# A change to a kernel

A Trainium2 kernel in raw Bass. Each change is traced through the code before it is run; then its result is given, and at the end why.

## The inputs

From the reference program:

~~~python
kernel_name = 'mk_conv_seq_d4_conv_nchw512_r2_53d69e'
~~~

The reference program's inputs, by name, type and shape:

~~~text
x: float32 [8, 256, 32, 32]
L0_conv_concepts: float32 [128, 32]
L0_conv_w_theta: float32 [32, 256]
L0_conv_w_phi: float32 [32, 256]
L0_conv_w_g: float32 [32, 256]
L0_conv_w_o: float32 [256, 32]
L0_conv_gamma_sa: float32 []
L0_conv_gamma_moca: float32 []
L1_conv_conv_w: float32 [10, 256]
L1_conv_conv_b: float32 [10]
L1_conv_lin1_w: float32 [40, 10]
L1_conv_lin2_w: float32 [10, 40]
L1_conv_gamma: float32 [1]
L2_conv_gn_scale: float32 [256]
L2_conv_gn_bias: float32 [256]
L2_conv_w_qkv: float32 [768, 256]
L2_conv_b_qkv: float32 [768]
L2_conv_w_proj: float32 [256, 256]
L2_conv_b_proj: float32 [256]
L3_conv_norm_w: float32 [256]
L3_conv_norm_b: float32 [256]
L3_conv_qkv_w: float32 [768, 256]
L3_conv_qkv_b: float32 [768]
L3_conv_proj_w: float32 [256, 256]
L3_conv_proj_b: float32 [256]
~~~

## The kernel

This version passes the check below. Parts that the changes do not touch are left out, as marked.

~~~python
from contextlib import ExitStack
import concourse.bass as bass
from concourse import mybir
B, C, N, P = 8, 256, 1024, 128
CT = C // P
HALF = 512
MT = N // P
D = 32
# ... lines 9 to 15 stand in the diff
NORM_PARTS = 4
NHEAD = C // D
EPS = 1e-5
QK_COLS = CT * 2 * 2 * P
V_COLS = CT * C
# ... lines 21 to 35 stand in the diff
    def leave(self, turns):
        assert self.k == self.per
        self.base, self.k = self.start + turns * self.per, 0
def wait(eng, sem, value):
    if isinstance(value, int) and value <= 0:
        return
    eng.wait_ge(sem, value)
def wait_apart(eng, sem, value, passed):
    if isinstance(value, int) and value <= 0:
        return
    eng.wait_ge(sem, value)
    if not isinstance(value, int):
        eng.sem_inc(passed, 1)
DVE_COST = {"v": 7, "post": 6, "stats": 25, "gn": 6, "qk": 15, "max": 6}
def window_jobs(post=False, prep=False, nxt=True, gn=False):
    jobs = [[] for _ in range(STEPS)]
# ... lines 52 to 63 left out
    if nxt:
        tiles = [("max", h, t, half) for h in range(H) for t in range(MT) for half in range(2)]
        load = [sum(DVE_COST[j[0]] for j in step) + 9 * (s % MT in range(1, 1 + NORM_PARTS))
                for s, step in enumerate(jobs)]
        steps = range(2, STEPS - 1)
# ... lines 69 to 76 left out
def program(nc, x, w_l0, w_o, concepts, concepts_t, gammas, conv_w, conv_wt, conv_b, lin1_t, lin2_t,
            qk_pack, v_pack, p_pack, w3_pack, b3_row, p3_pack, consts, out):
    f32, f32r = mybir.dt.float32, mybir.dt.float32r
    ALU, ACT, AX = mybir.AluOpType, mybir.ActivationFunctionType, mybir.AxisListType
    x_d = x.rearrange("b (t p) n -> b p t n", p=P)
    out_d = out.rearrange("b (t p) n -> b p t n", p=P)
    ctx = ExitStack()
    with ctx:
        def sb(name, shape, dt=f32):
            return ctx.enter_context(nc.sbuf_tensor(name, shape, dt))
        def sem(name):
            return ctx.enter_context(nc.semaphore(name))
        X = sb("X", [P, B, CT, N])
        QS = [sb(f"QS{i}", [3 * D + 2, H, N], f32r) for i in range(2)]
        KS = [sb(f"KS{i}", [3 * D + 2, H, N], f32r) for i in range(2)]
        HI = sb("HI", [P, 2, N], f32r)
        LO = sb("LO", [P, 2, N], f32r)
        VT = [sb(f"VT{i}", [P, MT, P]) for i in range(2)]
        PR = sb("PR", [P, 4, 2 * HALF])
        ACC = sb("ACC", [P, 2, 2 * HALF])
        OHU = [sb(f"OHU{i}", [P, 2, HALF]) for i in range(2)]
        OH = [[OHU[i][:, h, :] for h in range(2)] for i in range(2)]
        RC = sb("RC", [P, HALF])
# ... lines 100 to 103 left out
        ONES = sb("ONES", [P, P])
        XIN, XRES, XN = X[:, 0], X[:, 1], X[:, 2]
        WREG = X[:, 3].rearrange("p t n -> p (t n)")
        WREG2 = X[:, 4].rearrange("p t n -> p (t n)")
        WREG3 = X[:, 6].rearrange("p t n -> p (t n)")
# ... lines 109 to 113 left out
        WV_ALL = WREG[:, 1152:1152 + V_COLS + C]
        WV = WV_ALL[:, 0:V_COLS].rearrange("p (t c) -> p t c", t=CT)
        BV = WV_ALL[:, V_COLS:V_COLS + C]
        WP_ALL = WREG2[:, 0:P_COLS + CT]
        WP = WP_ALL[:, 0:P_COLS].rearrange("p (t c) -> p t c", t=CT)
        BP = WP_ALL[:, P_COLS:P_COLS + CT]
        P3_ALL = WREG2[:, 1024:1024 + P_COLS + 3 * CT]
        WP3 = P3_ALL[:, 0:P_COLS].rearrange("p (t c) -> p t c", t=CT)
        BP3 = P3_ALL[:, P_COLS:P_COLS + CT]
        GNS3 = P3_ALL[:, P_COLS + CT:P_COLS + 2 * CT]
# ... lines 124 to 130 stand in the diff
        VC = [HI[:, 1, C * n:C * n + C].bitcast(f32) for n in range(4)]
        S3 = [sb(f"S3{n}", [P, NHEAD, NHEAD]) for n in range(2)]
        M3 = sb("M3", [P, NHEAD])
        R3 = sb("R3", [P, 2, NHEAD])
        O3 = [LO[:, 1, C * n:C * n + C].bitcast(f32) for n in range(2)]
# ... lines 136 to 147 left out
        CST = sb("CST", [P, 3 * P + H])
        IDENT, GROUP, BLOCK, BMASK = (CST[:, 0:P], CST[:, P:2 * P], CST[:, 2 * P:3 * P], CST[:, 3 * P:3 * P + H])
        WL0 = sb("WL0", [P, CT, 3 * D])
        WO = sb("WO", [P, H, C])
# ... lines 152 to 154 left out
        CW = sb("CW", [P, C])
        CW3 = sb("CW3", [P, C])
# ... lines 157 to 164 left out
        E = PR[:, 0:2, :].rearrange("p a (j q) -> p (a j) q", q=P)
        PT = PR[:, 2:4, :].rearrange("p a (j q) -> p (a j) q", q=HALF)
# ... lines 167 to 174 left out
        NRM = PR[:, 0, :]
        NRI = PR[:, 1, :]
        PRB = PR[:, 2, :]
        PSM = sb("PSM", [P, 2])
        POOLED = sb("POOLED", [P, 1])
        PM = sb("PM", [P, H])
# ... lines 181 to 190 stand in the diff
        scaled = sem("scaled")
        ring_full = sem("ring_full")
        ring_free = sem("ring_free")
        dve_step = sem("dve_step")
        stage_ready = sem("stage_ready")
# ... lines 196 to 198 left out
        rows_in = sem("rows_in")
        st_full = sem("st_full")
        exp_done = sem("exp_done")
        pool_used = sem("pool_used")
        av_done = sem("av_done")
# ... lines 204 to 208 left out
        pe_ready = sem("pe_ready")
# ... lines 210 to 221 left out
        passed = sem("passed")
        y_out = sem("y_out")
        w3_in = sem("w3_in")
        qkv3 = sem("qkv3")
        copied3 = sem("copied3")
        k_used3 = sem("k_used3")
        s_ready3 = sem("s_ready3")
        e_done3 = sem("e_done3")
        p_ready3 = sem("p_ready3")
        pv_done3 = sem("pv_done3")
# ... lines 232 to 234 left out
        block = ctx.enter_context(nc.Block())
        def iteration(i, window, tallies, turns=None):
            u = 2 * i + 2
            last = isinstance(i, int) and i == B - 1
            first = isinstance(i, int) and i == 0
            window(u, 0, window_jobs(post=not first, prep=not last, gn=not last), i)
# ... lines 241 to 244 left out
            for t in range(MT):
                slot(b, t)
        @block.sync
        def _(sp):
            def load(dst, src, s):
# ... lines 250 to 256 stand in the diff
                        load(QS[par][D * j:D * j + D, h, :].bitcast(f32), q[rows, 0, :].bitcast(f32), stk[h])
                        load(KS[par][D * j:D * j + D, h, :].bitcast(f32), k[rows, 1, :].bitcast(f32), stk[h])
            def rows(u, par):
                for h in range(H):
                    wait(sp, negmax_ready, H * u + h + 1)
                    for r, src in ((3 * D, NMH), (3 * D + 1, NML)):
                        load(QS[par][r:r + 1, h, :].rearrange("o (p t) -> o p t", t=MT).bitcast(f32),
                             src[:, h, :].bitcast(f32), rows_in)
            load(CST[:, :], consts, w_in)
            load(WL0[:, :, :], w_l0.rearrange("(t p) o -> p t o", p=P), w_in)
            for b in range(H):
                load(X[:, b], x_d[b], x_in[0])
            load(GAM[:, :], gammas.broadcast_to([P, 3]), w_in)
            load(CON[:, :], concepts, w_in)
            sp.wait_ge(zeroed, 1)
            load(CWT[:, :, 0:K], conv_wt.rearrange("(t p) o -> p t o", p=P), w_in)
            load(L2T[:, 0:K], lin2_t, w_in)
            for j in range(H):
                load(WO[D * j:D * j + D, j, :], w_o, w_in)
                load(CONT[D * j:D * j + D, j, :], concepts_t, w_in)
                load(CW[D * j:D * j + K, :], conv_w, w_in)
                load(CB[D * j:D * j + K, :], conv_b, w_in)
                load(L1T[D * j:D * j + K, :], lin1_t, w_in)
            for b in range(H, B):
                load(X[:, b], x_d[b], x_in[1])
# ... lines 282 to 285 left out
            for g in range(2):
                sp.wait_ge(x_final, g + 1)
                for b in range(H * g, H * g + H):
                    load(out_d[b], X[:, b], x_out)
            sp.wait_ge(x_out, 16 * B)
            load(XIN, out_d[0], xin_in)
            load(WQK_ALL, qk_pack, wqk_in)
            load(WV_ALL, v_pack, wv_in)
            stacks(2, 0)
# ... lines 295 to 301 stand in the diff
                first, last = isinstance(i, int) and i == 0, isinstance(i, int) and i == B - 1
                if not last:
                    wait_apart(sp, xn_ready, CT * (i + 1), passed)
                    load(XIN, out_d[i + 1] if isinstance(i, int) else out_d[bass.ds(i + 1, 1)][0], xin_in)
                stacks(u + 1, 1)
                if not first:
                    wait_apart(sp, y_ready, i, passed)
                    load(out_d[i - 1] if isinstance(i, int) else out_d[bass.ds(i - 1, 1)][0], XRES, y_out)
# ... lines 310 to 312 left out
                wait_apart(sp, y_out, 16 * i, passed)
                load(XRES, out_d[i] if isinstance(i, int) else out_d[bass.ds(i, 1)][0], xres_in)
# ... lines 315 to 317 left out
            with sp.Fori(1, B - 1) as i:
                sp_iteration(i)
            sp_iteration(B - 1)
            sp.wait_ge(xn_ready, CT * B)
            load(XIN, out_d[0], xin_in)
            sp.wait_ge(y_ready, B)
            load(out_d[B - 1], XRES, y_out)
            sp.wait_ge(y_out, 16 * B)
            load(XRES, out_d[0], xres_in)
            def sp_batch(b):
                wait_apart(sp, xn_ready, CT * (B + b + 1), passed)
                load(XIN, out_d[b + 1] if isinstance(b, int) else out_d[bass.ds(b + 1, 1)][0], xin_in)
            def sp_store(b):
                wait_apart(sp, y_ready, B + b + 1, passed)
                load(out_d[b] if isinstance(b, int) else out_d[bass.ds(b, 1)][0], XRES, y_out)
                wait_apart(sp, y_out, 16 * (B + b + 1), passed)
# ... lines 334 to 341 stand in the diff
            sp.wait_ge(y_out, 16 * 2 * B)
        @block.tensor
        def _(pe):
            ring = Tally()
# ... lines 346 to 352 stand in the diff
            def qk_l0(g, which, half):
                dst = bank()
                for t in range(CT):
                    for j in range(H):
                        last = mm(dst[D * j:D * j + D, :], WL0[:, t, D * which:D * which + D],
                                  X[:, H * g + j, t, HALF * half:HALF * half + HALF],
                                  start=(t == 0), stop=(t == CT - 1))
                last.then_inc(ring_full, 1)
            def v_l0(g, part):
                dst = bank()
                for m in range(4):
                    mt = 4 * part + m
                    for j in range(H):
                        for t in range(CT):
                            last = mm(dst[:, P * m + D * j:P * m + D * j + D],
                                      X[:, H * g + j, t, P * mt:P * mt + P], WL0[:, t, 2 * D:3 * D],
                                      start=(t == 0), stop=(t == CT - 1))
                last.then_inc(ring_full, 1)
            def max_scores(u, par, h, t, half):
                if t == 0 and half == 0:
# ... lines 373 to 395 stand in the diff
                              start=(mt == 0), stop=(mt == MT - 1))
                if mt in POOL_TILES:
                    last.then_inc(av_done, 1)
            def sums(u, s):
                half, mt = s // MT, s % MT
                if mt not in POOL_TILES:
                    for h in range(H):
                        last = mm(SUM[D * h:D * h + D, :], ONES[:, 0:D],
                                  PR[:, (2 * s + h // 2) % 4, HALF * (h % 2):HALF * (h % 2) + HALF],
                                  start=(mt == FIRST_SUMMED), stop=False)
                    last.then_inc(av_done, 1)
                if mt == MT - 1:
                    wait(pe, pool_used, 2 * POOL_SUMS * (2 * u + half + 1))
                    for h in range(H):
                        last = mm(SUM[D * h:D * h + D, :], ONES[:, 0:D],
                                  ACC[:, h // 2, HALF * (h % 2):HALF * (h % 2) + HALF], start=False, stop=True)
                    last.then_inc(half_done, 1)
            def v_product(u, part, batch, unit):
                dst = bank()
                if part == 0:
                    pe.wait_ge(wv_in, 16)
                for m in range(4):
                    mt = 4 * part + m
                    for t in range(CT):
                        last = mm(dst[:, P * m:P * m + P], XN[:, t, P * mt:P * mt + P],
                                  WV[:, t, P * unit:P * unit + P], start=(t == 0), stop=(t == CT - 1))
                last.then_inc(ring_full, 1)
            def qk_product(which, half, batch, unit):
                dst = bank()
# ... lines 425 to 431 left out
            def group_sums(k, batch):
                dst = bank()
                wait(pe, gn_ready, 2 * batch + k + 1)
                mm(dst[:, 0:CT], GROUP, MV[:, :, 0] if k == 0 else S2[:, :],
                   start=True, stop=True).then_inc(ring_full, 1)
            def output_product(o, half, batch):
                dst = bank()
# ... lines 439 to 441 left out
                for t in range(CT):
                    last = mm(dst, WP[:, t, P * o:P * o + P], OH[t][half],
                              start=(t == 0), stop=(t == CT - 1))
                last.then_inc(ring_full, 1)
            def window(u, par, jobs, i, trail=True):
                def run(todo):
                    for job in todo:
                        if job[0] == "max":
                            max_scores(u + 1, 1 - par, *job[1:])
                        elif job[0] == "v" and i is None:
                            v_l0(1, job[1])
                        elif job[0] == "v":
                            v_product(u + 1, job[1], i + par, 1 - par)
                        elif job[0] == "qk":
                            qk_product(*job[1:], i + 1, par)
                        elif job[0] == "gn":
                            group_sums(job[1], i + 1)
# ... lines 459 to 472 stand in the diff
                    elif trail:
                        sums(u - 1, STEPS - 1)
                    run(jobs[s][3:])
            pe.wait_ge(scaled, 1)
# ... lines 477 to 492 left out
            values(1, 1, STEPS - 1)
            sums(1, STEPS - 1)
            pe.wait_ge(norm_done, 4 * NORM_PARTS)
            for g in range(2):
                pe.wait_ge(pe_ready, pe_need.add())
                for half in range(2):
                    cols = slice(HALF * half, HALF * half + HALF)
# ... lines 500 to 509 left out
                    pe.wait_ge(pe_ready, pe_need.add())
                    for n in range(4):
                        dst = bank()
# ... lines 513 to 516 left out
                    dst = bank()
# ... lines 518 to 520 left out
                pe.wait_ge(pe_ready, pe_need.add())
# ... lines 522 to 527 left out
                for half in range(2):
                    cols = slice(HALF * half, HALF * half + HALF)
                    dst = bank()
# ... lines 531 to 535 left out
                pe.wait_ge(pe_ready, pe_need.add())
# ... lines 537 to 539 left out
                pe.wait_ge(pe_ready, pe_need.add())
                mm(bank()[0:4 * K, 0:H], L1T[:, :], PM[:, :], start=True, stop=True).then_inc(ring_full, 1)
                all_read()
                dst = bank()
                for j in range(H):
                    last = mm(dst[D * j:D * j + D, 0:1], L2T[:, :], HID[:, j:j + 1], start=True, stop=True)
                last.then_inc(ring_full, 1)
                pe.wait_ge(pe_ready, pe_need.add())
                for j in range(H):
                    for t in range(CT):
                        for half in range(2):
                            mm(bank(), CW3[D * j:D * j + D, P * t:P * t + P],
                               PRB[D * j:D * j + D, HALF * half:HALF * half + HALF],
# ... lines 553 to 562 left out
                    for half in range(2):
                        max_scores(2, 0, h, t, half)
            for which in range(2):
                for half in range(2):
                    qk_product(which, half, 0, 1)
# ... lines 568 to 577 stand in the diff
            for o in range(CT):
                for half in range(2):
                    output_product(o, half, B - 1)
            def project3(half):
                for o in range(CT):
                    dst = bank()
                    for t in range(CT):
                        last = mm(dst, WP3[:, t, P * o:P * o + P], OT[:, t, HALF * half:HALF * half + HALF],
                                  start=(t == 0), stop=(t == CT - 1))
                    last.then_inc(ring_full, 1)
            def transpose3(n):
                wait(pe, o_ready3, n + 1)
                wait(pe, ot_done3, n - 1)
                at = n if isinstance(n, int) else tile_at[0]
                dst, src = (AV, SUM)[at % 2], O3[at % 2]
                for t in range(CT):
                    last = nc.tensor.transpose(dst[:, P * t:P * t + P], src[:, P * t:P * t + P], IDENT)
                last.then_inc(tr_done3, 1)
            tile_at = [0]
            def slot(b, t):
                n = MT * b + t
                first = isinstance(b, int) and b == 0
                if t == 0:
# ... lines 601 to 610 stand in the diff
                    project3((t // 4 + 1) % 2)
                if not (first and t < 3):
                    tile_at[0] = (t - 3) % MT
# ... lines 614 to 628 stand in the diff
            pe.wait_ge(ot_done3, MT * B)
            project3(1)
        @block.scalar
        def _(act):
            cs = Tally()
            def keep_half(u, par, half):
                wait(act, half_done, 2 * u + half + 1)
                wait(act, norm_done, NORM_PARTS * (2 * u + half))
                nc.scalar.activation(RC[:, :], SUM[:, :], ACT.Copy).then_inc(half_kept, 1)
# ... lines 638 to 650 stand in the diff
                        keep_half(u - 1, 1 - par, 1)
                    if s == MT:
                        keep_half(u, par, 0)
            act.wait_ge(cs_ready, cs.add())
            nc.scalar.activation(RWS[:, :], RW[:, :], ACT.Sqrt).then_inc(act_done, 1)
# ... lines 656 to 658 left out
            for g in range(2):
                for half in range(2):
                    act.wait_ge(cs_ready, cs.add())
                    nc.scalar.activation(E, E, ACT.Exp).then_inc(act_done, 1)
                act.wait_ge(cs_ready, cs.add())
                nc.scalar.activation(NRM, NRM, ACT.Sqrt).then_inc(act_done, 1)
                act.wait_ge(cs_ready, cs.add())
# ... lines 666 to 677 left out
            def exp3(n, at):
                wait(act, s_ready3, n + 1)
                nc.scalar.activation(S3[at % 2][:, :, :], S3[at % 2][:, :, :], ACT.Exp,
                                     scale=float(D) ** -0.5).then_inc(e_done3, 1)
            def keep3(n, at):
                wait(act, tr_done3, n + 1)
                nc.scalar.activation(OT[:, :, P * at:P * at + P],
                                     (AV, SUM)[at % 2][:, 0:C].rearrange("p (t q) -> p t q", t=CT),
                                     ACT.Copy).then_inc(ot_done3, 1)
            def slot(b, t):
                n = MT * b + t
                first = isinstance(b, int) and b == 0
                wait(act, qkv3, n + 1)
# ... lines 691 to 697 stand in the diff
                    keep3(n - 3, (t - 3) % MT)
                if t == MT - 1 and not (isinstance(b, int) and b == B - 1):
                    apply3(B + b + 1)
            apply3(B)
            tile_slots(0, slot)
# ... lines 703 to 709 left out
        def _(pool):
            gn = Tally()
            def norm_factors(batch, scale, bias):
                wait(pool, var_ready, batch + 1)
                def link(ins):
                    ins.then_inc(pool_gn, 1)
                    wait_apart(pool, pool_gn, gn.add(), passed)
                link(nc.gpsimd.tensor_tensor(RSTD[:, :], VE[:, :], MHALF[:, :], ALU.pow))
                link(nc.gpsimd.tensor_tensor(GA[:, :], RSTD[:, :], scale, ALU.mult))
                link(nc.gpsimd.tensor_tensor(GT[:, :], MG[:, :], GA[:, :], ALU.mult))
                link(nc.gpsimd.tensor_tensor(GB[:, :], bias, GT[:, :], ALU.subtract))
            def norm_apply(batch):
                pool.wait_ge(wqk_in, 16)
                norm_factors(batch, GNS, GNB)
                for t in range(CT):
                    nc.gpsimd.tensor_scalar(XN[:, t], XIN[:, t], GA[:, t:t + 1], GB[:, t:t + 1],
                                            ALU.mult, ALU.add).then_inc(xn_ready, 1)
            def window(u, par, jobs, i):
                for s in range(STEPS):
                    half, mt = s // MT, s % MT
# ... lines 730 to 736 stand in the diff
                            else:
                                wait_apart(pool, pool_used, 2 * POOL_SUMS * (2 * u + half) + 2 * (rank - 2)
                                           + pair + 1, passed)
                                so_far = ACC[:, pair, :]
                            nc.gpsimd.tensor_tensor(ACC[:, pair, :], so_far, PR[:, (2 * s + pair) % 4, :],
                                                    ALU.add).then_inc(pool_used, 1)
# ... lines 743 to 755 left out
            def products(n, at):
                wait(pool, p_ready3, n + 1)
                wait(pool, copied3, 2 * n + 2)
                wait(pool, o_ready3, n - 1)
                nc.gpsimd.tensor_tensor(
                    PV[at % 2].rearrange("p (h d g) -> p h d g", h=NHEAD, d=D),
                    S3[at % 2][:, :, :].unsqueeze(2).broadcast_to([P, NHEAD, D, NHEAD]),
                    VC[at % 4].rearrange("p (g d) -> p d g", d=D).unsqueeze(1).broadcast_to(
                        [P, NHEAD, D, NHEAD]), ALU.mult).then_inc(pv_done3, 1)
# ... lines 765 to 770 left out
            pool.wait_ge(w3_in, 16 * 3)
# ... lines 772 to 780 left out
        def _(dve):
            ring = Tally()
            steps = Tally()
            acts = Tally()
            def link(ins, alone=False):
                ins.then_inc(dve_step, 1)
                if alone:
                    wait_apart(dve, dve_step, steps.add(), passed)
                else:
                    dve.wait_ge(dve_step, steps.add())
            def bank():
                wait(dve, ring_full, ring.add())
                return RING[:, ring.slot(), :]
            def own():
                dve.wait_ge(ring_free, ring.now())
            def split_qk(bias, which, half, u, done):
# ... lines 797 to 802 left out
                nc.vector.scalar_tensor_tensor(out=LO[:, which, cols], in0=src, scalar=bias,
                                               in1=HI[:, which, cols].bitcast(f32), op0=ALU.add,
                                               op1=ALU.subtract).then_inc(ring_free, 1)
                if done:
                    own()
                    dve.sem_inc(stage_ready, 1)
            def keep_v(u, par, part, bias):
                src = bank()
                wait(dve, half_done, 2 * (u - 1))
                nc.vector.tensor_tensor(VT[par][:, 4 * part:4 * part + 4, :],
                                        src.rearrange("p (m c) -> p m c", c=P),
                                        bias.unsqueeze(1).broadcast_to([P, 4, P]),
                                        ALU.add).then_inc(ring_free, 1)
                own()
                dve.sem_inc(v_ready, 1)
            def row_max(u, par, h, t, half):
                nc.vector.tensor_reduce(out=MX[:, h, t, half:half + 1], in_=bank(), op=ALU.max,
                                        axis=AX.X).then_inc(ring_free, 1)
                if t == MT - 1 and half == 1:
                    own()
                    if h == 0:
                        wait(dve, rows_in, 2 * H * 16 * u)
# ... lines 825 to 827 left out
                    nc.vector.tensor_tensor(NML[:, h, :], NM[:, h, :], NMH[:, h, :].bitcast(f32),
                                            ALU.subtract).then_inc(negmax_ready, 1)
            def normalise(u, par, half, part):
# ... lines 831 to 835 left out
                nc.vector.tensor_tensor(OH[par][half][:, cols], OH[par][half][:, cols], RC[:, cols],
                                        ALU.mult).then_inc(norm_done, 1)
            def statistics(batch):
# ... lines 839 to 845 left out
                dve.sem_inc(gn_ready, 1)
            def group_stats(k, batch):
                src = bank()
                if k == 0:
                    nc.vector.tensor_copy(MG[:, :], src[:, 0:CT]).then_inc(ring_free, 1)
# ... lines 851 to 854 left out
                    dve.sem_inc(gn_ready, 1)
                else:
                    nc.vector.tensor_scalar(VE[:, :], src[:, 0:CT], EPS, None, ALU.add).then_inc(ring_free, 1)
                    own()
                    dve.sem_inc(var_ready, 1)
            def residual(o, half, batch, bias):
# ... lines 861 to 864 left out
                nc.vector.scalar_tensor_tensor(out=XRES[:, o, cols], in0=src, scalar=bias[:, o:o + 1],
                                               in1=XRES[:, o, cols], op0=ALU.add,
                                               op1=ALU.add).then_inc(ring_free, 1)
                if o == CT - 1 and half == 1:
                    own()
                    dve.sem_inc(y_ready, 1)
# ... lines 871 to 905 left out
            dve.sem_inc(zeroed, 1)
# ... lines 907 to 910 left out
            dve.sem_inc(scaled, 1)
            link(nc.vector.tensor_reduce(out=RW[:, :], in_=CW3[:, :], op=ALU.add, axis=AX.X))
            dve.sem_inc(cs_ready, 1)
            dve.wait_ge(act_done, acts.add())
# ... lines 915 to 931 left out
            def reread(dst, src):
                link(nc.vector.transpose(dst.rearrange("p (a c) -> p a c", c=D),
                                         src.rearrange("p (l a) -> p a l", a=D)))
                dve.sem_inc(pe_ready, 1)
            def add_to_x(g, half, gamma):
                for j in range(H):
                    for t in range(CT):
                        xs = X[:, H * g + j, t, HALF * half:HALF * half + HALF]
                        nc.vector.scalar_tensor_tensor(out=xs, in0=bank(), scalar=gamma, in1=xs,
                                                       op0=ALU.mult, op1=ALU.add).then_inc(ring_free, 1)
            for g in range(2):
                reread(LAT1, OHU[g][:, :, :].rearrange("p h q -> p (h q)"))
                for half in range(2):
                    cols = slice(HALF * half, HALF * half + HALF)
                    add_to_x(g, half, GAM[:, 0:1])
                    nc.vector.tensor_copy(ENC, bank()).then_inc(ring_free, 1)
                    for n in range(4):
                        src = bank().rearrange("p (j q) -> p j q", q=P)
                        link(nc.vector.tensor_reduce(out=CM4[:, n, :], in_=src, op=ALU.max, axis=AX.X))
                        nc.vector.tensor_tensor(E[:, H * n:H * n + H, :], src,
                                                CM4[:, n, :].unsqueeze(2).broadcast_to([P, H, P]),
                                                ALU.subtract).then_inc(ring_free, 1)
                    own()
                    dve.sem_inc(cs_ready, 1)
                    dve.wait_ge(act_done, acts.add())
# ... lines 957 to 960 left out
                    dve.sem_inc(pe_ready, 1)
                    for n in range(4):
                        nc.vector.tensor_copy(PT[:, :, P * n:P * n + P],
                                              bank().rearrange("p (j q) -> p j q", q=P)).then_inc(ring_free, 1)
                    nc.vector.tensor_copy(LATC[:, cols], bank()).then_inc(ring_free, 1)
# ... lines 966 to 969 left out
                for half in range(2):
                    cols = slice(HALF * half, HALF * half + HALF)
                    nc.vector.tensor_scalar(OM[:, cols], bank(), CB[:, :], None, ALU.add).then_inc(ring_free, 1)
                    own()
                    link(nc.vector.tensor_tensor(SQ[:, cols], OM[:, cols], OM[:, cols], ALU.mult))
                dve.sem_inc(pe_ready, 1)
                for half in range(2):
                    nc.vector.tensor_copy(NRM[:, HALF * half:HALF * half + HALF], bank()).then_inc(ring_free, 1)
                own()
                dve.sem_inc(cs_ready, 1)
                dve.wait_ge(act_done, acts.add())
# ... lines 981 to 985 left out
                dve.sem_inc(pe_ready, 1)
                nc.vector.tensor_scalar(HID[:, :], bank()[0:4 * K, 0:H], 0.0, None,
                                        ALU.max).then_inc(ring_free, 1)
                nc.vector.tensor_copy(ZE[:, :], bank()[:, 0:1]).then_inc(ring_free, 1)
                own()
                dve.sem_inc(cs_ready, 1)
                dve.wait_ge(act_done, acts.add())
                link(nc.vector.tensor_tensor(RG[:, :], ZE[:, :], GAM[:, 2:3], ALU.mult))
                link(nc.vector.tensor_scalar(CW3[:, :], CW[:, :], RG[:, :], None, ALU.mult))
                dve.sem_inc(pe_ready, 1)
                for j in range(H):
                    for t in range(CT):
                        for half in range(2):
                            xs = X[:, H * g + j, t, HALF * half:HALF * half + HALF]
                            nc.vector.tensor_tensor(xs, bank(), xs, ALU.add).then_inc(ring_free, 1)
                own()
                dve.sem_inc(x_final, 1)
# ... lines 1003 to 1016 left out
                        row_max(2, 0, h, t, half)
            for which in range(2):
                for half in range(2):
                    split_qk(BQK[:, 1, which:which + 1], which, half, 3, (which, half) == (1, 1))
# ... lines 1021 to 1027 stand in the diff
                ring.leave(TURNS)
                steps.leave(TURNS)
            iteration(B - 1, window, None)
            for part in range(NORM_PARTS):
                normalise(2 * B + 1, 1, 1, part)
# ... lines 1033 to 1065 stand in the diff
                nc.vector.tensor_reduce(out=O3[at % 2],
                                        in_=PV[at % 2].rearrange("p (c g) -> p c g", g=NHEAD),
                                        op=ALU.add, axis=AX.X).then_inc(o_ready3, 1)
# ... lines 1069 to 1077 stand in the diff
                    for o in range(CT):
                        residual(o, 1, B + b - 1, BP3)
                if t == 7:
                    for o in range(CT):
                        residual(o, 0, B + b, BP3)
                if t == 4 and not last:
                    statistics(B + b + 1)
# ... lines 1085 to 1103 stand in the diff
                residual(o, 1, 2 * B - 1, BP3)
def kernel(**inputs):
    import numpy as np
    import concourse.bacc as bacc
    from concourse.bass_utils import run_bass_kernel_spmd
# ... lines 1109 to 1111 left out
    def rows(w):
        return w.T.reshape(CT, P, C).transpose(1, 0, 2)
    def packs(wq, wk, wv, wp, bq, bk, bv, bp, scale, bias):
        qk = np.stack([rows(wq).reshape(P, CT, 2, P), rows(wk).reshape(P, CT, 2, P)], axis=3)
        bqk = np.stack([column(bq), column(bk)], axis=2)
        return (np.concatenate([qk.reshape(P, -1), bqk.reshape(P, -1), column(scale), column(bias)], axis=1),
                np.concatenate([rows(wv).reshape(P, -1), np.broadcast_to(bv[None], (P, C))], axis=1),
                np.concatenate([rows(wp).reshape(P, -1), column(bp)], axis=1))
    w2 = a["L2_conv_w_qkv"].reshape(C // D, 3, D, C)
    b2 = a["L2_conv_b_qkv"].reshape(C // D, 3, D)
    p2 = packs(*(w2[:, n].reshape(C, C) for n in range(3)), a["L2_conv_w_proj"],
               *(b2[:, n].reshape(C) for n in range(3)), a["L2_conv_b_proj"],
# ... lines 1124 to 1126 left out
    consts = np.concatenate([eye, np.kron(np.eye(P // 8), np.full((8, 8), 0.125)), block, block[:, ::D]],
                            axis=1).astype(np.float32)
    arrays = {
        "x": a["x"].reshape(B, C, N),
# ... lines 1131 to 1160 left out
~~~

## The check

Each version is built for the chip and then run in the instruction-level simulator with its race detector on. The run must end, and the outputs must be finite and agree with the reference within bounds. A version can fail by a data race, a semaphore race, a deadlock, NaN or inf, wrong values, a read of memory that it has not written, or a refusal by the build. The simulator fills memory that was never written with NaN and refuses most reads of bytes that still belong to an earlier tile.

## Change 1, to the kernel above

~~~diff
--- before.py
+++ after.py
@@ -9,7 +9,8 @@
 H = P // D
 K = 10
 STEPS = 2 * MT
-PAIRS = 2 * STEPS
+EXPS = H * STEPS
+BANKS = 3
 POOL_TILES = (0, 1, 3, 5)
 POOL_SUMS = len(POOL_TILES) - 1
 FIRST_SUMMED = 2
@@ -21,15 +22,17 @@
 P_COLS = CT * C
 W3_COLS = CT * 3 * C
 class Tally:
-    def __init__(self):
-        self.base, self.k = 0, 0
+    def __init__(self, banks=BANKS):
+        self.base, self.k, self.banks = 0, 0, banks
     def add(self, n=1):
         self.k += n
         return self.base + self.k
     def now(self):
         return self.base + self.k
     def slot(self):
-        return (self.k - 1) % 2
+        return (self.k - 1) % self.banks
+    def restart(self, banks):
+        self.base, self.k, self.banks = self.base + self.k, 0, banks
     def enter(self, turn, per):
         self.start, self.per = self.base + self.k, per
         self.base, self.k = self.start + turn * per, 0
@@ -124,7 +127,10 @@
         GNB3 = P3_ALL[:, P_COLS + 2 * CT:P_COLS + 3 * CT]
         W3_ALL = WREG3[:, 0:W3_COLS]
         W3 = W3_ALL.rearrange("p (t c) -> p t c", t=CT)
-        B3 = X[0:1, 7].rearrange("p t n -> p (t n)")[:, 0:3 * C]
+        TWO = slice(3 * D, 3 * D + 2)
+        B3 = X[TWO, 7].rearrange("p t n -> p (t n)")[:, 0:3 * C]
+        B3N = QS[0][TWO, 1, 0:3 * C]
+        B3S = QS[0][TWO, 0, 0:3 * C]
         PQ = X[:, 5].rearrange("p t n -> p (t n)")
         PV = [PR[:, 2 * n:2 * n + 2, :].rearrange("p a q -> p (a q)") for n in range(2)]
         QC = [HI[:, 0, C * n:C * n + C].bitcast(f32) for n in range(2)]
@@ -181,10 +187,11 @@
         HID = sb("HID", [4 * K, H])
         ZE = sb("ZE", [P, 1])
         RG = sb("RG", [P, 1])
-        ST = ctx.enter_context(nc.psum_tensor("ST", [P, 2, 2 * HALF], f32))
-        RING = ctx.enter_context(nc.psum_tensor("RING", [P, 2, HALF], f32))
+        ST = ctx.enter_context(nc.psum_tensor("ST", [P, BANKS, HALF], f32))
+        RING = ctx.enter_context(nc.psum_tensor("RING", [P, BANKS, HALF], f32))
         AV = ctx.enter_context(nc.psum_tensor("AV", [P, HALF], f32))
         SUM = ctx.enter_context(nc.psum_tensor("SUM", [P, HALF], f32))
+        V3 = [ST[:, 2, 0:C], RING[:, 2, 0:C]]
         x_in = [sem(f"x_in{b}") for b in range(2)]
         w_in = sem("w_in")
         zeroed = sem("zeroed")
@@ -250,7 +257,7 @@
                 sp.dma_start(dst, src).then_inc(s, 16)
             def stacks(u, par):
                 wait_apart(sp, stage_ready, u + 1, passed)
-                wait(sp, st_full, PAIRS * (u - 1))
+                wait(sp, st_full, EXPS * (u - 1))
                 for h in range(H):
                     rows = slice(D * h, D * h + D)
                     for j, (q, k) in enumerate(((HI, HI), (LO, HI), (HI, LO))):
@@ -295,7 +302,7 @@
             load(WP_ALL, p_pack, wp_in)
             load(P3_ALL, p3_pack, w3_in)
             load(W3_ALL, w3_pack, w3_in)
-            load(B3, b3_row, w3_in)
+            load(B3, b3_row.broadcast_to([2, 3 * C]), w3_in)
             rows(2, 0)
             def sp_iteration(i):
                 u = 2 * i + 2
@@ -334,8 +341,8 @@
                 load(XRES, out_d[b + 1] if isinstance(b, int) else out_d[bass.ds(b + 1, 1)][0], xres_in)
             sp_batch(0)
             with sp.Fori(1, B - 1) as b:
+                sp_batch(b)
                 sp_store(b - 1)
-                sp_batch(b)
             sp_store(B - 2)
             sp.wait_ge(y_ready, 2 * B)
             load(out_d[B - 1], XRES, y_out)
@@ -346,7 +353,7 @@
             pe_need = Tally()
             mm = nc.tensor.matmul
             def bank():
-                wait(pe, ring_free, ring.add() - 2)
+                wait(pe, ring_free, ring.add() - ring.banks)
                 return RING[:, ring.slot(), :]
             def all_read():
                 wait(pe, ring_free, ring.now())
@@ -373,23 +380,23 @@
                     wait(pe, stk[h], 96 * (u + 1))
                 mm(bank(), QS[par][0:3 * D, h, t:N:MT], KS[par][0:3 * D, h, HALF * half:HALF * half + HALF],
                    start=True, stop=True).then_inc(ring_full, 1)
-            def scores(u, par, s, pair):
+            def scores(u, par, s, heads):
                 half, mt = s // MT, s % MT
-                if s == 0 and pair == 0:
-                    wait(pe, rows_in, 2 * H * 16 * (u + 1))
-                wait(pe, exp_done, PAIRS * u + 2 * s + pair - 1)
-                for h in range(2):
-                    head = 2 * pair + h
-                    last = mm(ST[:, pair, HALF * h:HALF * h + HALF],
-                              KS[par][:, head, P * mt:P * mt + P],
-                              QS[par][:, head, HALF * half:HALF * half + HALF], start=True, stop=True)
-                last.then_inc(st_full, 1)
+                for h in heads:
+                    if s == 0 and h == 0:
+                        wait(pe, rows_in, 2 * H * 16 * (u + 1))
+                        wait(pe, exp_done, EXPS * u)
+                    else:
+                        wait(pe, exp_done, EXPS * u + H * s + h + 1 - BANKS)
+                    mm(ST[:, (H * s + h) % BANKS, :], KS[par][:, h, P * mt:P * mt + P],
+                       QS[par][:, h, HALF * half:HALF * half + HALF],
+                       start=True, stop=True).then_inc(st_full, 1)
             def values(u, par, s):
                 half, mt = s // MT, s % MT
                 if mt == 0:
                     wait(pe, half_kept, 2 * (2 * u + half))
                     wait(pe, v_ready, 2 * (u + 1))
-                wait(pe, exp_done, PAIRS * u + 2 * s + 2)
+                wait(pe, exp_done, EXPS * u + H * s + H)
                 for h in range(H):
                     last = mm(AV[D * h:D * h + D, :], VT[par][:, mt, D * h:D * h + D],
                               PR[:, (2 * s + h // 2) % 4, HALF * (h % 2):HALF * (h % 2) + HALF],
@@ -459,14 +466,15 @@
                         elif job[0] == "post":
                             output_product(*job[1:], i - 1)
                 for s in range(STEPS):
-                    scores(u, par, s, 0)
+                    scores(u, par, s, (0,))
                     run(jobs[s][0:1])
-                    scores(u, par, s, 1)
+                    scores(u, par, s, (1, 2))
                     run(jobs[s][1:2])
                     if s:
                         values(u, par, s - 1)
                     elif trail:
                         values(u - 1, 1 - par, STEPS - 1)
+                    scores(u, par, s, (3,))
                     run(jobs[s][2:3])
                     if s:
                         sums(u, s - 1)
@@ -568,10 +576,11 @@
             window(2, 0, window_jobs(prep=True, gn=True), 0, trail=False)
             window(3, 1, window_jobs(prep=True), 0)
             with pe.Fori(1, B - 1) as i:
-                assert ring.now() % 2 == 0
                 ring.enter(i - 1, RING_PER)
+                all_read()
                 iteration(i, window, None)
                 ring.leave(TURNS)
+            all_read()
             iteration(B - 1, window, None)
             values(2 * B + 1, 1, STEPS - 1)
             sums(2 * B + 1, STEPS - 1)
@@ -601,10 +610,10 @@
                     wait(pe, xn_ready, CT * (B + b + 1))
                 wait(pe, copied3, 2 * (n - 1))
                 wait(pe, k_used3, n - 1)
-                for c0, c1, dst in ((0, 2 * C, ST[:, t % 2, 0:HALF]), (2 * C, 3 * C, ST[:, t % 2, HALF:HALF + C])):
+                for c0, c1, dst in ((0, 2 * C, ST[:, t % 2, :]), (2 * C, 3 * C, V3[t % 2])):
                     for ct in range(CT):
                         mm(dst, XN[:, ct, P * t:P * t + P], W3[:, ct, c0:c1], start=(ct == 0), stop=False)
-                    last = mm(dst, ONES[0:1, :], B3[:, c0:c1], start=False, stop=True)
+                    last = mm(dst, KS[0][TWO, 0, 0:P], B3S[:, c0:c1], start=False, stop=True)
                 last.then_inc(qkv3, 1)
                 if not (first and t < 4) and t % 4 == 3:
                     wait(pe, ot_done3, n - 3)
@@ -614,15 +623,19 @@
                     transpose3(n - 3)
                 if t in (5, 6) and not (isinstance(b, int) and b == B - 1):
                     group_sums(t - 5, B + b + 1)
+            all_read()
+            ring.restart(2)
             pe.wait_ge(w3_in, 16 * 3)
+            pe.wait_ge(pe_ready, pe_need.add())
             for k in range(2):
                 group_sums(k, B)
             tile_slots(0, slot)
             with pe.Fori(1, B - 1) as b:
-                assert ring.now() % 2 == 0
                 ring.enter(b - 1, 6)
+                all_read()
                 tile_slots(b, slot)
                 ring.leave(TURNS)
+            all_read()
             tile_slots(B - 1, slot)
             for n in range(MT * B - 3, MT * B):
                 transpose3(n)
@@ -638,13 +651,16 @@
                 nc.scalar.activation(OH[par][half], AV[:, :], ACT.Copy).then_inc(half_kept, 1)
             def window(u, par, jobs, i, trail=True):
                 for s in range(STEPS):
-                    for pair in range(2):
-                        wait(act, st_full, PAIRS * u + 2 * s + pair + 1)
-                        wait(act, av_done, STEPS * u + s - 1)
-                        if (s - 2) % MT in POOL_TILES:
-                            wait(act, pool_used, 2 * POOL_SUMS * (2 * u + (s - 2) // MT)
-                                 + 2 * max(POOL_TILES.index((s - 2) % MT) - 1, 0) + pair + 1)
-                        nc.scalar.activation(PR[:, (2 * s + pair) % 4, :], ST[:, pair, :], ACT.Exp,
+                    for h in range(H):
+                        pair, one = h // 2, h % 2
+                        wait(act, st_full, EXPS * u + H * s + h + 1)
+                        if one == 0:
+                            wait(act, av_done, STEPS * u + s - 1)
+                            if (s - 2) % MT in POOL_TILES:
+                                wait(act, pool_used, 2 * POOL_SUMS * (2 * u + (s - 2) // MT)
+                                     + 2 * max(POOL_TILES.index((s - 2) % MT) - 1, 0) + pair + 1)
+                        nc.scalar.activation(PR[:, (2 * s + pair) % 4, HALF * one:HALF * one + HALF],
+                                             ST[:, (H * s + h) % BANKS, :], ACT.Exp,
                                              scale=1.0 if i is None else float(D) ** -0.5
                                              ).then_inc(exp_done, 1)
                     if s == 0 and trail:
@@ -691,7 +707,7 @@
                 wait(act, k_used3, n - 1)
                 nc.scalar.activation(QC[t % 2], ST[:, t % 2, 0:C], ACT.Copy).then_inc(copied3, 1)
                 wait(act, pv_done3, n - 3)
-                nc.scalar.activation(VC[t % 4], ST[:, t % 2, HALF:HALF + C], ACT.Copy).then_inc(copied3, 1)
+                nc.scalar.activation(VC[t % 4], V3[t % 2], ACT.Copy).then_inc(copied3, 1)
                 if not (first and t < 1):
                     exp3(n - 1, (t - 1) % MT)
                 if not (first and t < 3):
@@ -730,7 +746,7 @@
                     if mt in POOL_TILES[1:]:
                         rank = POOL_TILES.index(mt)
                         for pair in range(2):
-                            wait_apart(pool, exp_done, PAIRS * u + 2 * s + pair + 1, passed)
+                            wait_apart(pool, exp_done, EXPS * u + H * s + 2 * pair + 2, passed)
                             if rank == 1:
                                 wait_apart(pool, half_done, 2 * u + half, passed)
                                 so_far = PR[:, (2 * (s - 1) + pair) % 4, :]
@@ -1021,7 +1037,6 @@
             window(2, 0, window_jobs(prep=True, gn=True), 0, trail=False)
             window(3, 1, window_jobs(prep=True), 0)
             with dve.Fori(1, B - 1) as i:
-                assert ring.now() % 2 == 0
                 ring.enter(i - 1, RING_PER)
                 steps.enter(i - 1, 8 + 16 + 4 * NORM_PARTS + 6)
                 iteration(i, window, None)
@@ -1033,33 +1048,43 @@
             for o in range(CT):
                 for half in range(2):
                     residual(o, half, B - 1, BP)
-            def scores3(n, t):
-                wait(dve, copied3, 2 * n + 1)
+            ring.restart(2)
+            def step(ins):
+                ins.then_inc(dve_step, 1)
+                return steps.add()
+            def scores3(n, t, prior):
                 grid = [P, NHEAD, NHEAD, D]
-                ins = nc.vector.tensor_tensor(
-                    PQ.rearrange("p (h g d) -> p h g d", h=NHEAD, g=NHEAD),
-                    ST[:, t % 2, C:2 * C].rearrange("p (g d) -> p g d", d=D).unsqueeze(1).broadcast_to(grid),
-                    QC[t % 2].rearrange("p (h d) -> p h d", d=D).unsqueeze(2).broadcast_to(grid),
-                    ALU.mult)
-                ins.then_inc(k_used3, 1)
-                wait(dve, k_used3, n + 1)
-                wait(dve, pv_done3, n - 1)
-                link(nc.vector.tensor_reduce(out=S3[t % 2][:, :, :],
-                                             in_=PQ.rearrange("p (h g d) -> p h g d", h=NHEAD, g=NHEAD),
-                                             op=ALU.add, axis=AX.X))
-                link(nc.vector.tensor_reduce(out=M3[:, :], in_=S3[t % 2][:, :, :], op=ALU.max, axis=AX.X))
-                nc.vector.tensor_tensor(S3[t % 2][:, :, :], S3[t % 2][:, :, :],
-                                        M3[:, :].unsqueeze(2).broadcast_to([P, NHEAD, NHEAD]),
-                                        ALU.subtract).then_inc(s_ready3, 1)
-                wait(dve, s_ready3, n + 1)
-            def probabilities3(n, at):
-                wait(dve, e_done3, n + 1)
-                link(nc.vector.tensor_reduce(out=R3[:, 0, :], in_=S3[at % 2][:, :, :], op=ALU.add, axis=AX.X))
-                link(nc.vector.reciprocal(R3[:, 1, :], R3[:, 0, :]))
-                nc.vector.tensor_tensor(S3[at % 2][:, :, :], S3[at % 2][:, :, :],
-                                        R3[:, 1, :].unsqueeze(2).broadcast_to([P, NHEAD, NHEAD]),
-                                        ALU.mult).then_inc(p_ready3, 1)
-                wait(dve, p_ready3, n + 1)
+                if n is not None:
+                    S = S3[t % 2][:, :, :]
+                    products = PQ.rearrange("p (h g d) -> p h g d", h=NHEAD, g=NHEAD)
+                    wait(dve, copied3, 2 * n + 1)
+                    nc.vector.tensor_tensor(
+                        products,
+                        ST[:, t % 2, C:2 * C].rearrange("p (g d) -> p g d", d=D).unsqueeze(1).broadcast_to(grid),
+                        QC[t % 2].rearrange("p (h d) -> p h d", d=D).unsqueeze(2).broadcast_to(grid),
+                        ALU.mult).then_inc(k_used3, 1)
+                if prior is not None:
+                    E3 = S3[(t - 1) % 2][:, :, :]
+                    wait(dve, e_done3, prior + 1)
+                    summed = step(nc.vector.tensor_reduce(out=R3[:, 0, :], in_=E3, op=ALU.add, axis=AX.X))
+                if n is not None:
+                    wait(dve, k_used3, n + 1)
+                    wait(dve, pv_done3, n - 1)
+                    scored = step(nc.vector.tensor_reduce(out=S, in_=products, op=ALU.add, axis=AX.X))
+                if prior is not None:
+                    wait(dve, dve_step, summed)
+                    inverted = step(nc.vector.reciprocal(R3[:, 1, :], R3[:, 0, :]))
+                if n is not None:
+                    wait(dve, dve_step, scored)
+                    largest = step(nc.vector.tensor_reduce(out=M3[:, :], in_=S, op=ALU.max, axis=AX.X))
+                if prior is not None:
+                    wait(dve, dve_step, inverted)
+                    nc.vector.tensor_tensor(E3, E3, R3[:, 1, :].unsqueeze(2).broadcast_to([P, NHEAD, NHEAD]),
+                                            ALU.mult).then_inc(p_ready3, 1)
+                if n is not None:
+                    wait(dve, dve_step, largest)
+                    nc.vector.tensor_tensor(S, S, M3[:, :].unsqueeze(2).broadcast_to([P, NHEAD, NHEAD]),
+                                            ALU.subtract).then_inc(s_ready3, 1)
             def outputs3(n, at):
                 wait(dve, pv_done3, n + 1)
                 wait(dve, tr_done3, n - 1)
@@ -1069,9 +1094,7 @@
             def slot(b, t):
                 n = MT * b + t
                 first, last = isinstance(b, int) and b == 0, isinstance(b, int) and b == B - 1
-                scores3(n, t)
-                if not (first and t < 1):
-                    probabilities3(n - 1, (t - 1) % MT)
+                scores3(n, t, None if first and t < 1 else n - 1)
                 if not (first and t < 2):
                     outputs3(n - 2, (t - 2) % MT)
                 if t == 3 and not first:
@@ -1085,19 +1108,23 @@
                 if t in (5, 6) and not last:
                     group_stats(t - 5, B + b + 1)
             dve.wait_ge(w3_in, 16 * 3)
+            link(nc.vector.tensor_scalar(B3N, B3, -1.0, None, ALU.mult))
+            link(nc.vector.scalar_tensor_tensor(out=B3S, in0=B3N.bitcast(f32),
+                                                scalar=IDENT[TWO, 3 * D + 1:3 * D + 2],
+                                                in1=B3, op0=ALU.mult, op1=ALU.add))
+            dve.sem_inc(pe_ready, 1)
             statistics(B)
             for k in range(2):
                 group_stats(k, B)
             tile_slots(0, slot)
             with dve.Fori(1, B - 1) as b:
-                assert ring.now() % 2 == 0
                 ring.enter(b - 1, 6)
                 steps.enter(b - 1, 16 + 16 + 6)
                 tile_slots(b, slot)
                 ring.leave(TURNS)
                 steps.leave(TURNS)
             tile_slots(B - 1, slot)
-            probabilities3(MT * B - 1, MT - 1)
+            scores3(None, MT, MT * B - 1)
             for n in range(MT * B - 2, MT * B):
                 outputs3(n, n % MT)
             for o in range(CT):
~~~

### Trace

1. Hunks in order.
- Constants: `EXPS = H * STEPS` = 4·16 = 64, `BANKS = 3`. Tally gets `banks` and `restart`.
- `B3` moves to partitions 96..97 of X[:,7]; `B3N`, `B3S` are views of QS[0] partitions 96..97.
- PSUM: ST [P,3,512], RING [P,3,512], AV, SUM; `V3` is bank 2 of ST and of RING.
- `stacks` waits EXPS; the `b3_row` load is broadcast to 2 rows; the `sp_batch`/`sp_store` order in the last loop is swapped.
- PE: bank(), scores by head, values, window order, `all_read` around loops, the bias matmul with K=2, `ring.restart(2)`, a `pe_need` wait.
- ACT: exp per head, VC from V3. Pool: the exp_done count.
- DVE: scores3 merged with the probabilities, B3S built, one `pe_ready` increment.

2. PSUM space: 3+3+1+1 = 8 banks of 2 KiB, exactly the 8 banks. The old total was 4+2+1+1 = 8 as well.

3. Scores slots. For unit u, head h, step s, index e = 4s+h and bank e%3. The next unit begins at e=0, bank 0, while 64%3 = 1, so the previous unit's last e=63 sat in bank 0, 62 in bank 2 and 61 in bank 1. Does the change of phase lose a wait? At s=0, h=0 PE waits exp_done ≥ 64u, so all prior exps are finished. For h=1, 64u+0+1+1−3 = 64u−1, already met. For h=3, 64u+1: the exp of e=0 has read bank 0. At s=1, h=0, e=4 (bank 1): 64u+2, so e=1 is done. Exact.

4. Is there a deadlock from the full drain? ACT's exps of u−1 need st_full (issued), av_done ≥ 16(u−1)+14 and pool_used. At s=15 of u−1 PE has issued values for step 14, then scores head 3, then sums(14). The exp at s=15 waits av_done ≥ 16(u−1)+14, which means steps 0..13. Values of step 13 are issued at s=14, and step 13's own signal is in order there. The pool waits are met by earlier exps and other earlier work. PE then passes at u, s=0. keep_half(u−1,1) on ACT comes after unit u's s=0 exps; PE issues values(u−1,15) between scores (1,2) and (3), and sums after (3). Exp h=3 at s=0 waits av_done only when one==0: at h=2, 16u−1, so steps ≤14 of u−1. sums(u−1,14) came at s=15. No cycle here.

5. av_done at step s needs s−1 steps' signals, that is steps 0..s−2, whose PR slots (2s+pair)%4 match step s−2. In the window PE runs scores heads 0,1,2 of step s, values(s−1), scores 3, sums(s−1). Scores h=2 (e=4s+2) waits for exp e=4s−1, step s−1's last, which waited av_done ≥ s−2 at h=0 and h=2. Step s exp h=0 needs signal s−2, issued at window step s−1. Scores (3) at step s needs exp 4s, which needs that. Values(s−1) needs exp 4s. All of it is earlier or free.

6. Exp h=1 has no av_done wait and writes the other half of the same PR pair. ACT is strict FIFO, and the wait at h=0 covers the pair. Pool's pair sum waits 64u+4s+2·pair+2: exps of heads 0..2pair+1 complete. Pool's rank 1 also reads step s−1's pair, which is earlier. Correct.

7. stk[h] and stacks: `wait(sp, st_full, EXPS*(u-1))` means all scores of units below u−1 are done, matching 64 increments per unit. The prologue scores calls use the same window. Lines 477 to 492 are left out, so any scores call there cannot be checked; the opening group's max jobs use the ring.

8. RING with 3 banks. PE bank() waits ring_free ≥ k−3. Fori: enter sets base = start+turn·per and k = 0, so the slot restarts at 0. Before the loop the slot phase is arbitrary; `all_read()` waits ring_free ≥ base on each turn, so every bank is free at restart. DVE uses the same k. After the loop `leave` sets k=0 and base = start+turns·per; both sides match, and all_read comes again. Does the drain deadlock? DVE must read everything PE filled by the end of the turn without needing later PE work. DVE's jobs at the last steps: row_max with rows_in, split_qk with stk[h], normalise with half_kept. Max jobs end at step 14 (`range(2, STEPS - 1)`). Normalise for unit u half 1 takes place in the next window's steps 1..4. row_max's rows_in wait (2·4·16·u) concerns the rows of an earlier unit; the DMAs go out on negmax_ready. keep_v waits half_done 2(u−1). The reads therefore depend on earlier PE work.

9. all_read reads `ring.now()` after enter: a register expression, 0 + base. `wait` accepts non-int values. `own` on the DVE side uses ring.now() likewise.

10. restart(2): base=base+k, k=0, banks 2, on both PE and DVE. On PE all_read precedes it, so slots 0,1 are free and bank 2 becomes V3[1]. The last reader of RING bank 2 is a DVE residual, counted by ring_free. ST bank 2 as V3[0]: was it last read by exp? The `values(2B+1,1,15)` earlier in PE order waits exp_done at its end. ST banks 0,1 hold the same. Does all_read deadlock? DVE does residual(o, half, B−1) before its restart with no PE need beyond the output products. Fine.

11. Does `6` per turn with two banks stay even? project3 twice gives 4, group_sums 2, total 6; the slots restart anyway and all_read guards them. At the last batch no group_sums occur, but that is outside the loop. The in-loop all_read at turn b: are the outstanding bank reads finished by DVE without PE's next turn? In DVE's slot order, residual half 1 of the previous batch comes at t=3, half 0 at t=7. PE projects at t=3 and t=7 with half (t//4+1)%2: t=3 gives 1, t=7 gives 0. DVE at t=7 runs scores3(n,7), outputs3(n−2), then residual half 0. Everything those need: outputs3(n−2) needs pv_done3 ≥ n−1 and tr_done3 ≥ n−3, so transposes through index n−4. PE at t=7 issued transpose3(n−3). pv_done3 for n−2 needs p_ready3 n−1, which DVE produced at slot n−1. Satisfied; residual half 0 may need xres_in from SP.

12. SP order: sp_batch(b) is now before sp_store(b−1). sp_batch waits xn_ready ≥ 2(B+b+1), loads XIN for b+1. sp_store(b−1) waits y_ready ≥ B+b, stores XRES, then reloads XRES for b. xn_ready for batch B+b is by ScalarE after stats/group sums of B+b at t=4..6 of batch b−1. The slot order on ACT (`apply3(B + b + 1)` at t=7 of batch b) makes this wait met at t=7 of batch b−1. y_ready ≥ B+b comes from residual half 1 at t=3 of batch b. The new order follows that. Does XRES arrive late? Residual half 0 at t=7 of batch b−1 uses the load in store(b−2), issued in the preceding trip, before batch(b). No cycle.

13. B3S. Pool, PE and DVE wait w3_in ≥ 48, all three loads. Row 96 gets B3N·IDENT[96,97]=0 plus b, written as f32r, the rounded b. Row 97 gets −round(b)·1+b, the remainder. KS rows 96..97 multiply the negated maxima in scores, so they must act as ones; their writer lies in left-out lines, but scores already reads all 98 rows. The sum is b. Operands all start at partition 96, a legal row tile. QS[0] rows 96..97 were last read by unit 2B's scores, long finished by DVE's residuals; no `rows` for par 0 comes later. pe_ready follows the link wait.

14. scores3 lost the `s_ready3` and `p_ready3` waits. S3[t%2]: scored waits pv_done3 ≥ n−1, so products n−2 are done. summed reads E3 after e_done3 ≥ n, which follows the subtract. M3 rewritten at `largest`: the subtract of n−1 is behind e_done3. R3[1] rewritten by the reciprocal: multiply n−2 is behind pv_done3 ≥ n−1. In the final call n is None and that wait is absent, yet e_done3 there follows a subtract queued behind the multiply on VectorE, a strict FIFO by the Trainium skill's PSUM page. PQ: k_used3 before the reduce, and the `scored` wait before the next write. Step counts: 4 per slot ·8 = 32, plus 6 = 38 = 16+16+6.

15. V3 reuse: PE waits copied3 ≥ 2(n−1), the VC copy of n−2. For n=0 and 1, steps 10 and 3 cover it. V3 banks differ from RING 0,1 and ST 0,1, so V3 shares no bank with them.

16. Weighing: no fault appears. The riskiest access is V3[1] in RING bank 2, closed by `all_read()` before `ring.restart(2)`; next is R3[1], closed by `wait(dve, pv_done3, n - 1)`. The forecast is a pass, with doubt left in unprinted lines.

Verdict before the run: it passes the check (chance of passing: 80 in 100).

### Result

The version passed the check.

## Why change 1 passed

A near version failed with a data race:

~~~text
PsumBankConflict: PSUM bank conflict (core 0): Activation READ(ST) and the earlier PE WRITE(ST) both use PSUM bank 2, partitions 0-31, and nothing orders them: the earlier instruction is PE instruction #5115 and engine Activation is only synchronized with PE instructions through #5110.
Prior Instruction I-5198 :  PE Matmult out=[dt.float32@ST_set+1280:[[1536, 128], [1, 256]]] in=[dt.float32@X_set+13568:[[16384, 128], [1, 256]], dt.float32@X_set+5248:[[16384, 128], [1, 128]]] start_tensor_calc=False stop_tensor_calc=False tile_size=(128, 128) tile_position=(0, 0) 
[cut]
~~~

From that version to this one:

~~~diff
--- before.py
+++ after.py
@@ -23,6 +23,6 @@
 W3_COLS = CT * 3 * C
 class Tally:
-    def __init__(self):
-        self.base, self.k = 0, 0
+    def __init__(self, banks=BANKS):
+        self.base, self.k, self.banks = 0, 0, banks
     def add(self, n=1):
         self.k += n
@@ -31,5 +31,7 @@
         return self.base + self.k
     def slot(self):
-        return (self.k - 1) % BANKS
+        return (self.k - 1) % self.banks
+    def restart(self, banks):
+        self.base, self.k, self.banks = self.base + self.k, 0, banks
     def enter(self, turn, per):
         self.start, self.per = self.base + self.k, per
@@ -190,5 +192,5 @@
         AV = ctx.enter_context(nc.psum_tensor("AV", [P, HALF], f32))
         SUM = ctx.enter_context(nc.psum_tensor("SUM", [P, HALF], f32))
-        V3 = [ST[:, 2, C * n:C * n + C] for n in range(2)]
+        V3 = [ST[:, 2, 0:C], RING[:, 2, 0:C]]
         x_in = [sem(f"x_in{b}") for b in range(2)]
         w_in = sem("w_in")
@@ -352,5 +354,5 @@
             mm = nc.tensor.matmul
             def bank():
-                wait(pe, ring_free, ring.add() - BANKS)
+                wait(pe, ring_free, ring.add() - ring.banks)
                 return RING[:, ring.slot(), :]
             def all_read():
@@ -622,4 +624,6 @@
                 if t in (5, 6) and not (isinstance(b, int) and b == B - 1):
                     group_sums(t - 5, B + b + 1)
+            all_read()
+            ring.restart(2)
             pe.wait_ge(w3_in, 16 * 3)
             pe.wait_ge(pe_ready, pe_need.add())
@@ -1045,4 +1049,5 @@
                 for half in range(2):
                     residual(o, half, B - 1, BP)
+            ring.restart(2)
             def step(ins):
                 ins.then_inc(dve_step, 1)
~~~

PE writes tile n's V while ScalarE may still be copying tile n−1's V: `wait(pe, copied3, 2 * (n - 1))` finishes only the copies through tile n−2. Consecutive tiles therefore need different PSUM banks. `V3 = [ST[:, 2, 0:C], RING[:, 2, 0:C]]` gives each parity its own bank, so that wait suffices.

The near version had `V3 = [ST[:, 2, C * n:C * n + C] for n in range(2)]`: disjoint columns of one bank. Its message decodes to V of t=1. `ST_set+1280` is bank 2, column 256; the stationary operand at `X_set+5248` is XN with ct=1, t=1 (4096+1024+128). ScalarE's read is likely tile 0's VC copy, the only read of ST bank 2 in this phase. Its wait on `qkv3` reaches tile 0's last matmul. With six matmuls a tile, #5110 ending tile 0 makes #5115 tile 1's second V matmul, which fits the message.

The deciding rule is in the message and in the Trainium skill's PSUM page: two engines collide per bank and 32-partition quadrant, disjoint columns included.

All eight banks were taken, so RING bank 2 had to leave the rotation. `ring.restart(2)` on PE and DVE does that with `self.banks`, and PE's `all_read()` first drains the old readers.

On a chip. No chip run of this version is shown, and a pass in the simulator leaves that open.

The trace in hindsight. The forecast was right. Steps 10 and 15 decided it: step 10 frees RING bank 2 through `all_read()`, and step 15 covers reuse after two tiles. Neither says outright that tiles n−1 and n must not share a bank, which is what the near version broke.

Step 5 is false in "Values(s-1) needs exp 4s": the wait is for a count of 4s, so the last index is 4s−1. Step 15 is false in "steps 10 and 3 cover it": step 10 alone covers n=0 and n=1; step 3 treats score slots.

Steps 7, 8, 11, 12 and 13 lean partly on left-out lines (prologue scores, max jobs, the `xres_in` wait, the layer-3 writer of `xn_ready`, the rows of ones in KS). The pass shows that the simulator finds no fault in these.

To carry over. When a double-buffered PSUM tile is moved, check that its two parities lie in different banks wherever the writer waits only for the reader of two tiles back. If a bank is taken from a rotating ring for this, check that both sides restart with the same count after a drain.
